# A change to a kernel

A Trainium2 kernel in raw Bass. Each change is traced through the code before it is run; then its result is given, and at the end why.

## The inputs

The reference program's inputs, by name, type and shape:

~~~text
x: float32 [64, 128, 128]
ctx_1024: float32 [64, 77, 128]
fside_BxSxS2_0: float32 [64, 128, 77]
mask_BxSxS2_ff0: float32 [64, 128, 77]
L0_attn_w_qkv: float32 [384, 128]
L0_attn_w_swiglu: float32 [256, 128]
L0_attn_w_out: float32 [128, 128]
L0_xattn_Wq: float32 [128, 128]
L0_xattn_bq: float32 [128]
L0_xattn_Wk: float32 [128, 128]
L0_xattn_bk: float32 [128]
L0_xattn_Wv: float32 [128, 128]
L0_xattn_bv: float32 [128]
L0_xattn_Wo: float32 [128, 128]
L0_xattn_bo: float32 [128]
L0_ffn_router_w: float32 [8, 128]
L0_ffn_expert_bias: float32 [8]
L0_ffn_w1: float32 [8, 256, 128]
L0_ffn_w3: float32 [8, 256, 128]
L0_ffn_w2: float32 [8, 128, 256]
L0_ffn_sw1: float32 [2, 256, 128]
L0_ffn_sw3: float32 [2, 256, 128]
L0_ffn_sw2: float32 [2, 128, 256]
L1_attn_W_in: float32 [128, 512]
L1_attn_b_in: float32 [512]
L1_attn_conv_w: float32 [256, 1, 4]
L1_attn_conv_b: float32 [256]
L1_attn_x_proj_w: float32 [256, 48]
L1_attn_dt_proj_w: float32 [16, 256]
L1_attn_dt_bias: float32 [256]
L1_attn_A_log: float32 [256, 16]
L1_attn_D_param: float32 [256]
L1_attn_W_out: float32 [256, 128]
L1_attn_b_out: float32 [128]
L1_xattn_Wq: float32 [128, 1024]
L1_xattn_bq: float32 [1024]
L1_xattn_Wk: float32 [128, 1024]
L1_xattn_bk: float32 [1024]
L1_xattn_Wv: float32 [128, 1024]
L1_xattn_bv: float32 [1024]
L1_xattn_Wo: float32 [1024, 128]
L1_xattn_bo: float32 [128]
L1_xattn_ln_gamma: float32 [128]
L1_xattn_ln_beta: float32 [128]
L1_ffn_w_gate: float32 [512, 128]
L1_ffn_w_up: float32 [512, 128]
L1_ffn_w_down: float32 [128, 512]
~~~

## The kernel

This version passes the check below. Parts that the changes do not touch are left out, as marked.

~~~python
from contextlib import ExitStack
import numpy as np
import concourse.bass as bass
from concourse import mybir
F32 = mybir.dt.float32
BF16 = mybir.dt.bfloat16
U32 = mybir.dt.uint32
ALU = mybir.AluOpType
ACT = mybir.ActivationFunctionType
AX = mybir.AxisListType
ds = bass.ds
B, T, D = 64, 128, 128
S2 = 77
GB = 4
NG = B // GB
GT = GB * T
ROW = D + 2
REGION = B * T
LONGEST = B * T // GT
TILES = 2 * B * T // GT + 7
FILL_ROWS = 16
FILLS = 33
EARLY = 3
NO_ROW = 1e6
# ... lines 25 to 60 stand in the diff
                for name in WEIGHTS[phase]:
                    sp.dma_start(core.w[name][:], core.ins[name]).then_inc(core.landed[phase].sem, 16)
        @block.scalar
        def _(act):
            for g in range(EARLY):
                act.dma_start(core.x[:, g * GB:(g + 1) * GB, :],
                              core.ins["x"][g * GB:(g + 1) * GB, :, :].rearrange("b t d -> t b d")
                              ).then_inc(core.x_early[g].sem, 16)
        @block.gpsimd
        def _(pool):
            nc.gpsimd.memset(core.fill[:, :, 0:D], 0.0)
            nc.gpsimd.memset(core.fill[:, :, D], NO_ROW)
            nc.gpsimd.memset(core.fill[:, :, D + 1], 0.0)
            nc.gpsimd.memset(core.minus_half[:, :], -0.5)
            nc.gpsimd.memset(core.euler[:, :], float(np.e))
# ... lines 76 to 120 stand in the diff
    with ExitStack() as ctx:
        def sb(name, shape, dt=F32):
# ... lines 123 to 132 stand in the diff
        q_ms = sb("a_q_ms", [128, GB])
# ... lines 134 to 154 left out
        x_in = sig("a_x_in", 16)
# ... lines 156 to 181 left out
        th_g_ready = sig("a_th_g_ready")
# ... lines 183 to 196 stand in the diff
                if g > EARLY:
                    sp.wait_ge(x_in.sem, x_in.at(g - EARLY, 0))
                sp.dma_start(x[:, g * GB:(g + 1) * GB, :],
                             core.ins["x"][g * GB:(g + 1) * GB, :, :].rearrange("b t d -> t b d")
                             ).then_inc(x_in.sem, 16)
            for phase in "bmsc":
                for name in WEIGHTS[phase]:
                    sp.dma_start(core.w[name][:], core.ins[name]).then_inc(core.landed[phase].sem, 16)
            for n in range(FILLS):
# ... lines 206 to 211 stand in the diff
                pool.wait_ge(x_squared.sem, x_squared.at(g, 1))
# ... lines 213 to 248 left out
        def _(act):
# ... lines 250 to 312 left out
            def step(g):
# ... lines 314 to 326 left out
                    tanh_g(g)
# ... lines 328 to 333 stand in the diff
                dve.wait_ge(w_ready.sem, w_ready.at(g, 1))
# ... lines 335 to 339 left out
            def mean_y(g):
                dve.wait_ge(den_ready.sem, den_ready.at(g, 1))
                nc.vector.reciprocal(den[:, :], den[:, :]).then_inc(y_steps.sem, 1)
# ... lines 343 to 362 left out
            def add_up(g):
                here = x[:, g * GB:(g + 1) * GB, :]
                dve.wait_ge(o_ready.sem, o_ready.at(g, 1))
                nc.vector.scalar_tensor_tensor(here, here, 2.0, o_ps[:, :, :], ALU.mult,
# ... lines 367 to 373 stand in the diff
                if on(g - 1):
                    hidden(g - 1)
                if on(g + 1):
                    mean_y(g + 1)
# ... lines 378 to 383 stand in the diff
                pe.wait_ge(x_normed.sem, x_normed.at(g, 1))
# ... lines 385 to 391 left out
            def project(g, bank, which, done):
# ... lines 393 to 396 left out
                last.then_inc(done.sem, 1)
# ... lines 398 to 469 left out
            pe.wait_ge(core.landed["a"].sem, core.landed["a"].value)
            over_periods(step)
def phase_cross0(core):
# ... lines 473 to 476 left out
    slots, v_slots = 5, 6
    with ExitStack() as ctx:
        def sb(name, shape, dt=F32):
# ... lines 480 to 489 stand in the diff
        side_sum = sb("b_side_sum", [128, slots, S2])
# ... lines 491 to 509 left out
        loaded = sig("b_loaded", 48)
# ... lines 511 to 531 left out
        x_steps = sig("b_x_steps", 2)
        def on(i, k):
            return not isinstance(i, int) or 0 <= i + k < B
# ... lines 535 to 547 stand in the diff
                             ).then_inc(loaded.sem, 16)
                if behind(i, slots):
                    sp.wait_ge(side_ready.sem, side_ready.at(i - slots, 1))
                for n, name in enumerate(("fside", "mask")):
                    sp.dma_start(side[:, s, n, :], core.ins[name][ds(i, 1), :, :].rearrange("a t s -> (a t) s")
# ... lines 553 to 558 stand in the diff
                pool.wait_ge(top_ready.sem, top_ready.at(i, 1))
                nc.gpsimd.tensor_tensor(p[:, s, :, :], p[:, s, :, :],
                                        top[:, s, :].unsqueeze(2).broadcast_to([128, heads, S2]),
                                        ALU.subtract).then_inc(lowered.sem, 1)
            def divide(i, s):
                pool.wait_ge(norm_steps.sem, norm_steps.at(i, 2))
                nc.gpsimd.tensor_tensor(p[:, s, :, :], p[:, s, :, :],
                                        norm[:, s, :].unsqueeze(2).broadcast_to([128, heads, S2]),
                                        ALU.mult).then_inc(p_normed.sem, 1)
            def add_side(i, s):
                pool.wait_ge(loaded.sem, loaded.at(i, 48))
                if behind(i, slots):
                    pool.wait_ge(biased.sem, biased.at(i - slots, 1))
                nc.gpsimd.tensor_tensor(side_sum[:, s, :], side[:, s, 0, :], side[:, s, 1, :],
                                        ALU.add).then_inc(side_ready.sem, 1)
            def add_bo(i, s):
                pool.wait_ge(x_normed.sem, x_normed.at(i, 1))
                nc.gpsimd.tensor_tensor(x[:, ds(i, 1), :].rearrange("p a d -> p (a d)"), xs[:, s, :],
                                        core.w["b_bo"][:, :], ALU.add).then_inc(bo_added.sem, 1)
            def step(i, s):
                if on(i, 3):
                    lower(i + 3, (s + 3) % slots)
                if on(i, 2):
                    divide(i + 2, (s + 2) % slots)
                if on(i, 5):
                    add_side(i + 5, s)
                    add_bo(i + 5, s)
            around(pool, step)
        @block.scalar
        def _(act):
# ... lines 589 to 623 left out
            def step(i, s):
# ... lines 625 to 635 left out
# ... lines 636 to 641 stand in the diff
# ... lines 642 to 651 left out
            def values(i, s):
# ... lines 653 to 656 left out
                own = v_own[:, i % v_slots, :].rearrange("p (j r c) -> p j r c", j=per, r=quads)[:, :, :, 0:dk]
# ... lines 658 to 670 left out
            def sums(i, s):
# ... lines 672 to 674 left out
                nc.vector.reciprocal(norm[:, s, :], norm[:, s, :]).then_inc(norm_steps.sem, 1)
            def leave(i, s):
# ... lines 677 to 679 left out
                nc.vector.tensor_tensor(here, y_ps, here, ALU.add).then_inc(x_steps.sem, 1)
                dve.wait_ge(x_steps.sem, x_steps.at(i, 1))
                nc.vector.bn_stats(core.stats[:, ds(i, 1), :].rearrange("p a s -> p (a s)"),
                                   here).then_inc(x_steps.sem, 1)
            def step(i, s):
# ... lines 685 to 690 left out
                if on(i, 5):
# ... lines 692 to 697 stand in the diff
# ... lines 698 to 701 left out
            def project(i, s):
                pe.wait_ge(xT_ready.sem, xT_ready.at(i, 1))
                pe.wait_ge(loaded.sem, loaded.at(i, 48))
# ... lines 705 to 773 left out
def phase_moe(core):
    nc = core.nc
    with ExitStack() as ctx:
        table = [ctx.enter_context(nc.sbuf_tensor(f"m_table{n}", [128, TILES], U32)) for n in range(2)]
        core.y_dram = nc.dram_tensor("m_y_scratch", [2 * B * T, D], F32, kind="Internal").ap()
        route_and_share(core, table)
        run_experts(core, table, core.y_dram)
def route_and_share(core, table):
    nc = core.nc
    x = core.x
    shared_units, routed, top_k = 4, 8, 2
    slots = 5
    with ExitStack() as ctx:
        def sb(name, shape, dt=F32):
# ... lines 788 to 800 stand in the diff
        xs = sb("m_xs", [128, slots, top_k, GB, ROW])
# ... lines 802 to 812 left out
        gap = sb("m_pair_gap", [128, GB])
# ... lines 814 to 817 left out
        index = sb("m_index", [128, slots, top_k * GB], U32)
# ... lines 819 to 847 left out
# ... lines 848 to 854 stand in the diff
        downed = sig("m_downed")
        left = sig("m_left")
# ... lines 857 to 865 stand in the diff
                if g >= slots:
                    all_scattered(pool, g - slots)
                nc.gpsimd.tensor_copy(xs[:, g % slots, :, :, D], core.w["m_ids"][:, :, g * GB:(g + 1) * GB]
                                      ).then_inc(ids_set.sem, 1)
            def power(g):
                pool.wait_ge(route_steps.sem, route_steps.at(g, 10))
                nc.gpsimd.tensor_tensor(gap[:, :], core.euler[:, 0:GB], gap[:, :], ALU.pow).then_inc(powered.sem, 1)
# ... lines 873 to 1144 left out
def run_experts(core, table, y_dram):
    nc = core.nc
    halves = 2
    x_slots, w_slots, y_slots = 5, 3, 5
    with ExitStack() as ctx:
        def sb(name, shape, dt=F32):
# ... lines 1151 to 1163 stand in the diff
        silu = sb("e_silu", [128, halves, GT])
        h = sb("e_h", [128, 2, halves, GT])
        y = sb("e_y", [128, y_slots, GB, D])
        index = sb("e_index", [128, y_slots, GB], U32)
# ... lines 1168 to 1171 left out
        x_in = [sig(f"e_x_in{n}", 16) for n in range(x_slots)]
        w_in = [sig(f"e_w_in{n}", 16) for n in range(w_slots)]
# ... lines 1174 to 1177 left out
        h_ready = sig("e_h_ready", halves)
# ... lines 1179 to 1192 stand in the diff
                first = sp.value_load(table[0][0:1, t:t + 1], min_val=0, max_val=8 * REGION)
                owner = sp.value_load(table[1][0:1, t:t + 1], min_val=0, max_val=7)
# ... lines 1195 to 1210 stand in the diff
                pool.wait_ge(indexed.sem, indexed.at(t, 1))
                pool.wait_ge(y_ready.sem, y_ready.at(t, 1))
                for j in range(GB):
                    nc.gpsimd.indirect_dma_start(
                        y_dram[:, :], bass.IndirectOffsetOnAxis(index[:, t % y_slots, j:j + 1], 0),
                        y[:, t % y_slots, j, :], None, bounds_check=2 * B * T - 1,
                        oob_is_err=False).then_inc(scattered[t % y_slots].sem, 16)
            for t in range(TILES - y_slots, TILES):
                all_scattered(pool, t)
        @block.scalar
        def _(act):
            def copy_xT(t):
                act.wait_ge(x_turned.sem, x_turned.at(t, 1))
                if t >= 2:
                    act.wait_ge(up_ready.sem, up_ready.at(t - 2, halves))
                nc.scalar.activation(xT[:, t % 2, :], turn_ps[:, :], ACT.Copy).then_inc(xT_ready.sem, 1)
            def open_gate(t, n):
                act.wait_ge(up_ready.sem, up_ready.at(t, n + 1))
                if t >= 1:
                    act.wait_ge(h_ready.sem, h_ready.at(t - 1, n + 1))
                nc.scalar.activation(silu[:, n, :], g_ps[:, n, :], ACT.Silu).then_inc(silu_ready.sem, 1)
            copy_xT(0)
            for t in range(TILES):
                if t + 1 < TILES:
                    copy_xT(t + 1)
                for n in range(halves):
                    open_gate(t, n)
        @block.vector
        def _(dve):
            def take_index(t):
                landed(dve, x_in, t)
                if t >= y_slots:
                    all_scattered(dve, t - y_slots)
                nc.vector.tensor_copy(index[:, t % y_slots, :], xg[:, t % x_slots, :, D]).then_inc(indexed.sem, 1)
            def hidden(t, n):
                dve.wait_ge(silu_ready.sem, silu_ready.at(t, n + 1))
                if t >= 2:
                    dve.wait_ge(downed.sem, downed.at(t - 2, 1))
                nc.vector.tensor_tensor(h[:, t % 2, n, :], silu[:, n, :], u_ps[:, n, :],
                                        ALU.mult).then_inc(h_ready.sem, 1)
            def weigh(t):
                dve.wait_ge(downed.sem, downed.at(t, 1))
                for j in range(GB):
                    last = nc.vector.tensor_scalar(y[:, t % y_slots, j, :], o_ps[:, t % 2, j * D:(j + 1) * D],
                                                   xg[:, t % x_slots, j, D + 1:D + 2], None, ALU.mult)
                last.then_inc(y_ready.sem, 1)
            for t in range(TILES):
                take_index(t)
                hidden(t, 0)
                if t >= 1:
                    weigh(t - 1)
                hidden(t, 1)
            weigh(TILES - 1)
# ... lines 1264 to 1301 left out
def phase_scan(core):
# ... lines 1303 to 1305 left out
    deep = 4
# ... lines 1307 to 1313 left out
    def turn_of(g, n):
        return g * len(inline) + inline.index(n)
# ... lines 1316 to 1319 left out
    with ExitStack() as ctx:
        def sb(name, shape, dt=F32):
# ... lines 1322 to 1331 stand in the diff
        conv_bias = sb("s_conv_bias", [128, halves])
        early = sb("s_early", [128, halves, taps - 1])
        skip_w = sb("s_skip_w", [128, halves, 128])
        shift = sb("s_shift", [128, B])
# ... lines 1336 to 1350 left out
        read = sb("s_read", [128, deep, halves, GT])
# ... lines 1352 to 1354 left out
        state = ps("s_state_ps", [128, halves, GT])
# ... lines 1356 to 1363 stand in the diff
        fold_laid = sig("s_fold_laid", 4)
# ... lines 1365 to 1376 left out
        folded = sig("s_first_folded", 9)
        rooted = sig("s_first_rooted")
# ... lines 1379 to 1414 left out
        x_steps = sig("s_x_steps")
# ... lines 1416 to 1426 left out
        core.vp_dram = nc.dram_tensor("c_vp_scratch", [B * S2, 16 * 128], F32, kind="Internal").ap()
        lot_in = [sig(f"s_lot_in{n}", 16) for n in range(lot_slots)]
        core.lot_out = [sig(f"s_lot_out{n}", 16) for n in range(stages)]
# ... lines 1430 to 1445 left out
        def lot_width(j):
            return min(128, B * S2 - 128 * j)
# ... lines 1448 to 1451 left out
        def head_rows(h):
# ... lines 1453 to 1460 stand in the diff
                if g >= deep:
# ... lines 1462 to 1468 stand in the diff
                                 ).then_inc(slot.sem, 16)
# ... lines 1470 to 1474 left out
            def load_b(g, c):
# ... lines 1476 to 1478 left out
                own = slice(per_chunk * c, per_chunk * (c + 1))
                sp.dma_start(b_sb[:, own, :].rearrange("p n t -> p (n t)"),
                             bc_dram[ds(g, 1), own, :].rearrange("a n t -> a (n t)").broadcast_to(
                                 [128, per_chunk * GT])).then_inc(b_in[c].sem, 16)
            def load_c(g, c):
                slot = c_in[c % 2]
                if c >= 2:
                    sp.wait_ge(read_out.sem, read_out.at(g, inline_upto(per_chunk * (c - 1))))
                    sp.wait_ge(aside_read.sem, aside_read.at(g, aside_upto(per_chunk * (c - 1))))
# ... lines 1488 to 1494 stand in the diff
                                 [128, per_chunk * GT])).then_inc(slot.sem, 16)
# ... lines 1496 to 1504 left out
            def load_lot(j):
                slot = lot_in[j % lot_slots]
                if j >= lot_slots:
                    sp.wait_ge(lot_made.sem, lot_made.at(parts * (j - lot_slots) + parts - 1, 1))
                    sp.wait_ge(slot.sem, slot.at(j // lot_slots, 0))
# ... lines 1510 to 1522 left out
            for g in range(NG):
# ... lines 1524 to 1542 left out
                store_lots(g + 1, 0, 1)
# ... lines 1544 to 1549 stand in the diff
            nc.gpsimd.memset(one_part[:, :], 1.0 / D).then_inc(fold_begun.sem, 1)
# ... lines 1551 to 1566 left out
            def fix_conv(g, s):
# ... lines 1568 to 1570 left out
                first = conv[:, :, :, 0:taps - 1]
# ... lines 1572 to 2185 left out
def phase_cross1(core):
# ... lines 2187 to 2195 left out
    with ExitStack() as ctx:
        def sb(name, shape, dt=F32):
# ... lines 2198 to 2207 stand in the diff
# ... lines 2208 to 2227 left out
        loaded = sig("c_loaded", 16)
# ... lines 2229 to 2243 left out
        inner_eps = sig("c_inner_eps")
# ... lines 2245 to 2250 stand in the diff
        def on(i):
            return 0 <= i < B
        def over_steps(step):
            for i in range(-begin, B + 2):
# ... lines 2255 to 2262 left out
        for i in range(-begin, B + 2):
# ... lines 2264 to 2268 left out
            for kind, what in here:
# ... lines 2270 to 2284 stand in the diff
                stored = min(units, (((i + 1) * S2 - 1) // 128 + 1) * heads * 128 // 512)
                for n, out in enumerate(lot_out):
                    sp.wait_ge(out.sem, out.at(-(-(stored - n) // len(lot_out)), 0))
                slot = vp_in[i % vp_slots]
                if i >= vp_slots:
                    sp.wait_ge(y_ready.sem, y_ready.at(i - vp_slots, 1))
                    sp.wait_ge(slot.sem, slot.at(i // vp_slots, 0))
                whole = 128 * (lumps - 1)
                own = vp_dram[i * S2:(i + 1) * S2, :].rearrange("s (h d) -> (s h) d", d=128)
                sp.dma_start(vp[:, i % vp_slots, 0:lumps - 1, :],
                             own[0:whole, :].rearrange("(c p) d -> p c d", p=128)).then_inc(slot.sem, 16)
                sp.dma_start(vp[0:last_lump, i % vp_slots, lumps - 1, :], own[whole:rows, :]).then_inc(slot.sem, 16)
            def step(i):
                if (i + ahead_k + 3) % GB == 0 and on(i + ahead_k + 3):
                    load_group((i + ahead_k + 3) // GB)
                if on(i + ahead_v):
                    load_values(i + ahead_v)
            load_group(0)
            for name in WEIGHTS["q"]:
# ... lines 2304 to 2309 stand in the diff
                pool.wait_ge(x_normed.sem, x_normed.at(i, 1))
# ... lines 2311 to 2335 left out
            def first_root(g):
                own = slice(g * GB, (g + 1) * GB)
# ... lines 2338 to 2360 left out
        def _(act):
# ... lines 2362 to 2397 left out
            def step(i):
# ... lines 2399 to 2406 left out
                if on(i + 2):
# ... lines 2408 to 2413 stand in the diff
                for el in range(g * GB, (g + 1) * GB):
                    last = nc.vector.bn_stats(core.stats[:, el, :], x[:, el, :])
                last.then_inc(first_steps.sem, 1)
            def first_fold(g):
                dve.wait_ge(first_steps.sem, first_steps.at(g, 1))
                for el in range(g * GB, (g + 1) * GB):
                    last = nc.vector.bn_aggr(first_mv[:, el, :], core.stats[:, el, :])
                last.then_inc(first_steps.sem, 1)
            def normalise(i):
# ... lines 2423 to 2426 left out
                nc.vector.tensor_scalar(xs[:, i % 2, :], x[:, i, :], first_mv[:, i, 0:1], first_mv[:, i, 1:2],
                                        ALU.subtract, ALU.mult).then_inc(x_normed.sem, 1)
# ... lines 2429 to 2440 left out
            def sums(i):
# ... lines 2442 to 2447 left out
                nc.vector.reciprocal(norm[:, i % 2, :], norm[:, i % 2, :]).then_inc(norm_steps.sem, 1)
            def inner_sum(i):
# ... lines 2450 to 2455 left out
                nc.vector.bn_stats(inner_stats[:, :], inner[:, i % 2, :]).then_inc(inner_steps.sem, 1)
# ... lines 2457 to 2459 left out
            def inner_norm(i):
                dve.wait_ge(inner_rstd.sem, inner_rstd.at(i, 1))
                nc.vector.tensor_scalar(inner[:, i % 2, :], inner[:, i % 2, :], inner_mv[:, i % 2, 0:1],
                                        inner_mv[:, i % 2, 1:2], ALU.subtract,
# ... lines 2464 to 2470 stand in the diff
                    first_stats(el // GB + 2)
# ... lines 2472 to 2487 left out
            first_fold(0)
# ... lines 2489 to 2494 stand in the diff
                if number >= 2:
# ... lines 2496 to 2501 left out
            def make_key(u, n):
                g, h = u // GB, 4 * (u % GB) + n
                mine = key_no[(u, n)]
                pe.wait_ge(loaded.sem, loaded.at(g, 16))
# ... lines 2506 to 2538 left out
            def mix(i):
                slot = vp_in[i % vp_slots]
# ... lines 2541 to 2561 left out
def phase_quantised(core):
# ... lines 2563 to 2568 left out
    pairs = B // 2
    half_n = D // 2
    with ExitStack() as ctx:
        def sb(name, shape, dt=F32):
# ... lines 2573 to 2582 stand in the diff
# ... lines 2583 to 2601 left out
        stats = sb("q_stats", [128, GB, 6])
        mean = sb("q_mean", [128, GB])
        gap = sb("q_gap", [128, GB])
        spread = sb("q_spread", [128, GB])
        rstd = sb("q_rstd", [128, GB])
# ... lines 2607 to 2619 left out
        x_steps = sig("q_x_steps", 3)
# ... lines 2621 to 2644 left out
        def around(eng, step):
            for g in range(-2, 2):
                step(g)
            with eng.Fori(2, NG - 2) as g:
# ... lines 2649 to 2656 stand in the diff
                sp.wait_ge(result_ready.sem, result_ready.at(g, 1))
                sp.dma_start(core.out[ds(g * GB, GB), :, :].rearrange("b t d -> t b d"),
                             result[:, :, :]).then_inc(stored.sem, 16)
            sp.wait_ge(stored.sem, stored.at(NG - 1, 16))
        @block.gpsimd
        def _(pool):
            nc.gpsimd.memset(whole[:, :], to_whole)
            nc.gpsimd.memset(ones[:, :], 1.0).then_inc(ones_ready.sem, 1)
            def normalise(g):
# ... lines 2666 to 2668 left out
                nc.gpsimd.tensor_tensor(xs[:, :, :], x[:, ds(g * GB, GB), :],
                                        core.mean[:, ds(g * GB, GB)].unsqueeze(2).broadcast_to([128, GB, 128]),
                                        ALU.subtract).then_inc(x_centred.sem, 1)
# ... lines 2672 to 2679 left out
            def finish(g):
                mean_even, spread_even = stats[:, :, 1], stats[:, :, 2]
                mean_odd, spread_odd = stats[:, :, 4], stats[:, :, 5]
# ... lines 2683 to 2938 left out
def build(nc, ins, out):
    with ExitStack() as ctx:
        core = Core(nc, ctx, ins, out)
        core.x = core.sb("x", [128, B, 128])
# ... lines 2943 to 2948 stand in the diff
        core.neg_rate = core.sb("neg_rate", [128, 2, 16])
        core.rms_eps = core.sb("rms_eps", [128, 2 * GB])
        core.key_bias = core.sb("key_bias", [128, 16])
        core.folded = ctx.enter_context(nc.semaphore("folded"))
        core.rooted = ctx.enter_context(nc.semaphore("rooted"))
        core.rows_dram = nc.dram_tensor("m_rows_scratch", [FILLS * 128 * FILL_ROWS, ROW], F32, kind="Internal").ap()
        core.filled = Landed(ctx.enter_context(nc.semaphore("filled")), FILLS)
        core.x_early = [Landed(ctx.enter_context(nc.semaphore(f"x_early{g}")), 1) for g in range(EARLY)]
        core.w = {}
        core.landed = {phase: Landed(ctx.enter_context(nc.semaphore(f"weights_{phase}")), len(names))
                       for phase, names in WEIGHTS.items()}
        def place(phases, within):
            for phase in phases:
                for name in WEIGHTS[phase]:
                    keep = ctx if name == "ident" else within
                    core.w[name] = keep.enter_context(nc.sbuf_tensor(f"w_{name}", list(ins[name].shape), F32))
        place("sc", ctx)
        with ExitStack() as layer0:
            place("abm", layer0)
# ... lines 2968 to 2983 stand in the diff
        self.value = 16 * count
# ... lines 2985 to 3075 left out
~~~

## The check

Each version is built for the chip and then run in the instruction-level simulator with its race detector on. The run must end, and the outputs must be finite and agree with the reference within bounds. A version can fail by a data race, a semaphore race, a deadlock, NaN or inf, wrong values, a read of memory that it has not written, or a refusal by the build. The simulator fills memory that was never written with NaN and refuses most reads of bytes that still belong to an earlier tile. The race detector takes semaphore waits and drains, with what follows from them, as order. Queue order serves between TensorE's matmuls and transposes, except in the row-tile case below; on another engine it does not order a compute instruction's write after an earlier compute instruction's read, whatever the distance. It also counts as data races, when nothing orders them, two engines on one PSUM bank and 32-partition quadrant, reads included; two matmuls from different row tiles of one tiling mode into one bank and quadrant; and two Pool instructions in which different Q7 cores both read or both write the same 16 partitions, the cores being counted from each operand's start partition. A wait on an engine's compute instruction covers its earlier compute instructions. Most reads of SBUF or PSUM bytes last written under another tensor's name are refused, padding included.

## Change 1, to the kernel above

~~~diff
--- before.py
+++ after.py
@@ -25,36 +25,33 @@
 LN_EPS = 1e-5
 RMS_EPS = 1.1920929e-07
 class Signal:
-    def __init__(self, sem, per_pass=1, first=1):
+    def __init__(self, sem, per_pass):
         self.sem = sem
         self.per_pass = per_pass
-        self.first = first
     def at(self, done, k):
-        return done * self.per_pass + k + self.first
+        return done * self.per_pass + k
 def behind(i, n):
     return not isinstance(i, int) or i >= n
-def open_signals(nc, signals, landed):
-    with nc.Block() as block:
-        @block.sync
-        def _(sp):
-            for weights in landed:
-                sp.wait_ge(weights.sem, weights.value)
-            for signal in signals:
-                sp.sem_inc(signal.sem, 1)
-def close_signals(nc, signals):
-    with nc.Block() as block:
-        @block.gpsimd
-        def _(pool):
-            for signal in signals:
-                nc.gpsimd.sem_clear(signal.sem)
+def clear_spent(core, sp):
+    for signal in core.spent:
+        sp.sem_clear(signal.sem)
 class Core:
     def __init__(self, nc, ctx, ins, out):
         self.nc, self.ctx, self.ins, self.out = nc, ctx, ins, out
+        self.spent, self.spent_ctx = [], ExitStack()
+        self.own, self.own_ctx = [], ExitStack()
     def sb(self, name, shape, dt=F32):
         return self.ctx.enter_context(self.nc.sbuf_tensor(name, shape, dt))
+    def next_signals(self):
+        self.spent_ctx.close()
+        self.spent, self.spent_ctx = self.own, self.own_ctx
+        self.own, self.own_ctx = [], ExitStack()
+    def sig(self, name, per_pass=1):
+        self.own.append(Signal(self.own_ctx.enter_context(self.nc.semaphore(name)), per_pass))
+        return self.own[-1]
 def setup(core):
     nc = core.nc
-    with nc.Block() as block:
+    with nc.Block(no_gpsimd_drain=True) as block:
         @block.sync
         def _(sp):
             for phase in "a":
@@ -76,45 +73,40 @@
             nc.gpsimd.memset(core.ln_eps[:, :], LN_EPS)
             nc.gpsimd.memset(core.rms_eps[:, 0:GB], 4 * RMS_EPS)
             nc.gpsimd.memset(core.rms_eps[:, GB:2 * GB], RMS_EPS)
-def finish_statistics(core, name):
+def root_of_spread(core, act, name):
+    done = "abc".index(name)
+    act.wait_ge(core.folded, 8 * done + 4)
+    core.nc.scalar.activation(core.stat_root[:, :], core.rstd[:, :], ACT.Sqrt).then_inc(core.rooted, 1)
+def finish_statistics(core, dve, name):
     nc = core.nc
     half_n = D // 2
-    with ExitStack() as ctx:
-        gap, root, turn = (ctx.enter_context(nc.sbuf_tensor(f"{name}_{what}", [128, B], F32))
-                           for what in ("gap", "root", "newton"))
-        block = ctx.enter_context(nc.Block())
-        folded, rooted = core.folded, core.rooted
-        done = "abc".index(name)
-        mean_even, spread_even = core.stats[:, :, 1], core.stats[:, :, 2]
-        mean_odd, spread_odd = core.stats[:, :, 4], core.stats[:, :, 5]
-        @block.scalar
-        def _(act):
-            act.wait_ge(folded, 8 * done + 4)
-            nc.scalar.activation(root[:, :], core.rstd[:, :], ACT.Sqrt).then_inc(rooted, 1)
-        @block.vector
-        def _(dve):
-            nc.vector.tensor_tensor(gap[:, :], mean_even, mean_odd, ALU.subtract)
-            nc.vector.tensor_tensor(core.rstd[:, :], spread_even, spread_odd, ALU.add).then_inc(folded, 1)
-            nc.vector.tensor_tensor(core.mean[:, :], mean_even, mean_odd, ALU.add)
-            dve.wait_ge(folded, 8 * done + 1)
-            nc.vector.scalar_tensor_tensor(gap[:, :], gap[:, :], half_n / 2.0, gap[:, :],
-                                           ALU.mult, ALU.mult).then_inc(folded, 1)
-            dve.wait_ge(folded, 8 * done + 2)
-            nc.vector.tensor_tensor(core.rstd[:, :], core.rstd[:, :], gap[:, :], ALU.add).then_inc(folded, 1)
-            dve.wait_ge(folded, 8 * done + 3)
-            nc.vector.tensor_scalar(core.rstd[:, :], core.rstd[:, :], 1.0 / D, LN_EPS,
-                                    ALU.mult, ALU.add).then_inc(folded, 1)
-            nc.vector.tensor_scalar(core.mean[:, :], core.mean[:, :], 0.5, None, ALU.mult)
-            dve.wait_ge(rooted, done + 1)
-            nc.vector.reciprocal(root[:, :], root[:, :]).then_inc(folded, 1)
-            dve.wait_ge(folded, 8 * done + 5)
-            nc.vector.tensor_tensor(turn[:, :], core.rstd[:, :], root[:, :], ALU.mult).then_inc(folded, 1)
-            dve.wait_ge(folded, 8 * done + 6)
-            nc.vector.scalar_tensor_tensor(turn[:, :], turn[:, :], -0.5, root[:, :],
-                                           ALU.mult, ALU.mult).then_inc(folded, 1)
-            dve.wait_ge(folded, 8 * done + 7)
-            nc.vector.scalar_tensor_tensor(core.rstd[:, :], turn[:, :], 1.5, root[:, :],
-                                           ALU.add, ALU.mult).then_inc(folded, 1)
+    done = "abc".index(name)
+    folded = core.folded
+    gap, root, turn = core.stat_gap, core.stat_root, core.stat_turn
+    mean_even, spread_even = core.stats[:, :, 1], core.stats[:, :, 2]
+    mean_odd, spread_odd = core.stats[:, :, 4], core.stats[:, :, 5]
+    nc.vector.tensor_tensor(gap[:, :], mean_even, mean_odd, ALU.subtract)
+    nc.vector.tensor_tensor(core.rstd[:, :], spread_even, spread_odd, ALU.add).then_inc(folded, 1)
+    nc.vector.tensor_tensor(core.mean[:, :], mean_even, mean_odd, ALU.add)
+    dve.wait_ge(folded, 8 * done + 1)
+    nc.vector.scalar_tensor_tensor(gap[:, :], gap[:, :], half_n / 2.0, gap[:, :],
+                                   ALU.mult, ALU.mult).then_inc(folded, 1)
+    dve.wait_ge(folded, 8 * done + 2)
+    nc.vector.tensor_tensor(core.rstd[:, :], core.rstd[:, :], gap[:, :], ALU.add).then_inc(folded, 1)
+    dve.wait_ge(folded, 8 * done + 3)
+    nc.vector.tensor_scalar(core.rstd[:, :], core.rstd[:, :], 1.0 / D, LN_EPS,
+                            ALU.mult, ALU.add).then_inc(folded, 1)
+    nc.vector.tensor_scalar(core.mean[:, :], core.mean[:, :], 0.5, None, ALU.mult)
+    dve.wait_ge(core.rooted, done + 1)
+    nc.vector.reciprocal(root[:, :], root[:, :]).then_inc(folded, 1)
+    dve.wait_ge(folded, 8 * done + 5)
+    nc.vector.tensor_tensor(turn[:, :], core.rstd[:, :], root[:, :], ALU.mult).then_inc(folded, 1)
+    dve.wait_ge(folded, 8 * done + 6)
+    nc.vector.scalar_tensor_tensor(turn[:, :], turn[:, :], -0.5, root[:, :],
+                                   ALU.mult, ALU.mult).then_inc(folded, 1)
+    dve.wait_ge(folded, 8 * done + 7)
+    nc.vector.scalar_tensor_tensor(core.rstd[:, :], turn[:, :], 1.5, root[:, :],
+                                   ALU.add, ALU.mult).then_inc(folded, 1)
 def phase_aft(core):
     nc = core.nc
     x = core.x
@@ -123,10 +115,9 @@
             return ctx.enter_context(nc.sbuf_tensor(name, shape, dt))
         def ps(name, shape, dt=F32):
             return ctx.enter_context(nc.psum_tensor(name, shape, dt))
-        signals = []
+        core.next_signals()
         def sig(name, per_pass=1):
-            signals.append(Signal(ctx.enter_context(nc.semaphore(name)), per_pass))
-            return signals[-1]
+            return core.sig(name, per_pass)
         square = sb("a_square", [128, 3, GB, 128])
         x_ms = sb("a_x_ms", [128, GB])
         k_ms = sb("a_k_ms", [128, GB])
@@ -183,14 +174,13 @@
         h_steps = sig("a_h_steps", 2)
         o_ready = sig("a_o_ready")
         added = sig("a_added")
+        measured = sig("a_measured")
         def on(g):
             return 0 <= g < NG
         def over_periods(step):
             for g in range(-4, NG + 1):
                 step(g)
-        open_signals(nc, signals, [])
-        ctx.callback(close_signals, nc, signals)
-        block = ctx.enter_context(nc.Block())
+        block = ctx.enter_context(nc.Block(no_gpsimd_drain=True))
         @block.sync
         def _(sp):
             for g in range(EARLY, NG):
@@ -206,6 +196,8 @@
                 own = slice(n * 128 * FILL_ROWS, (n + 1) * 128 * FILL_ROWS)
                 sp.dma_start(core.rows_dram[own, :].rearrange("(p r) d -> p (r d)", r=FILL_ROWS),
                              core.fill[:, :, :].rearrange("p r d -> p (r d)")).then_inc(core.filled.sem, 16)
+            clear_spent(core, sp)
+            sp.wait_ge(core.landed["b"].sem, core.landed["b"].value)
         @block.gpsimd
         def _(pool):
             def x_rms_of(g):
@@ -328,6 +320,7 @@
                 if on(g + 2):
                     tanh_q(g + 2)
             over_periods(step)
+            root_of_spread(core, act, "a")
         @block.vector
         def _(dve):
             def weigh(g):
@@ -367,7 +360,8 @@
                                                ALU.add).then_inc(added.sem, 1)
                 dve.wait_ge(added.sem, added.at(g, 1))
                 for j in range(GB):
-                    nc.vector.bn_stats(core.stats[:, g * GB + j, :], x[:, g * GB + j, :])
+                    last = nc.vector.bn_stats(core.stats[:, g * GB + j, :], x[:, g * GB + j, :])
+                last.then_inc(measured.sem, 1)
             def step(g):
                 if on(g + 1):
                     weigh(g + 1)
@@ -378,6 +372,8 @@
                 if on(g - 1):
                     add_up(g - 1)
             over_periods(step)
+            dve.wait_ge(measured.sem, measured.at(NG - 1, 1))
+            finish_statistics(core, dve, "a")
         @block.tensor
         def _(pe):
             def turn_x(g):
@@ -480,10 +476,9 @@
             return ctx.enter_context(nc.sbuf_tensor(name, shape, dt))
         def ps(name, shape, dt=F32):
             return ctx.enter_context(nc.psum_tensor(name, shape, dt))
-        signals = []
+        core.next_signals()
         def sig(name, per_pass=1):
-            signals.append(Signal(ctx.enter_context(nc.semaphore(name)), per_pass))
-            return signals[-1]
+            return core.sig(name, per_pass)
         shift = sb("b_shift", [128, B])
         ctxT = sb("b_ctxT", [128, slots, S2])
         side = sb("b_side", [128, slots, 2, S2])
@@ -535,13 +530,12 @@
         def around(eng, step):
             for i in range(-6, B + 1):
                 step(i, i % slots)
-        open_signals(nc, signals, [core.landed["b"]])
-        ctx.callback(close_signals, nc, signals)
-        block = ctx.enter_context(nc.Block())
+        block = ctx.enter_context(nc.Block(no_gpsimd_drain=True))
         @block.sync
         def _(sp):
             def load(i, s):
-                sp.wait_ge(loaded.sem, loaded.at(i, 0))
+                if behind(i, 1):
+                    sp.wait_ge(loaded.sem, loaded.at(i, 0))
                 if behind(i, slots):
                     sp.wait_ge(projected.sem, projected.at(i - slots, 1))
                 sp.dma_start(ctxT[:, s, :], core.ins["ctxT"][:, ds(i, 1), :].rearrange("p a s -> p (a s)")
@@ -553,6 +547,9 @@
                                  ).then_inc(loaded.sem, 16)
             for i in range(B):
                 load(i, i % slots)
+            clear_spent(core, sp)
+            sp.wait_ge(core.landed["m"].sem, core.landed["m"].value)
+            sp.wait_ge(core.filled.sem, core.filled.value)
         @block.gpsimd
         def _(pool):
             def lower(i, s):
@@ -636,6 +633,7 @@
                 if on(i, 0):
                     copy_c(i, s)
             around(act, step)
+            root_of_spread(core, act, "b")
         @block.vector
         def _(dve):
             nc.vector.scalar_tensor_tensor(shift[:, :], core.mean[:, :], -1.0, core.rstd[:, :],
@@ -692,6 +690,8 @@
                     keys(i + 5, s)
                     values(i + 5, s)
             around(dve, step)
+            dve.wait_ge(x_steps.sem, x_steps.at(B - 1, 2))
+            finish_statistics(core, dve, "b")
         @block.tensor
         def _(pe):
             def turn_x(i, s):
@@ -788,13 +788,9 @@
             return ctx.enter_context(nc.sbuf_tensor(name, shape, dt))
         def ps(name, shape, dt=F32):
             return ctx.enter_context(nc.psum_tensor(name, shape, dt))
-        signals, landings = [], []
+        core.next_signals()
         def sig(name, per_pass=1):
-            signals.append(Signal(ctx.enter_context(nc.semaphore(name)), per_pass))
-            return signals[-1]
-        def from_zero(name, per_pass):
-            landings.append(Signal(core.ctx.enter_context(nc.semaphore(name)), per_pass, 0))
-            return landings[-1]
+            return core.sig(name, per_pass)
         ones = sb("m_ones", [128, 128])
         which = sb("m_which", [128, top_k, GB * routed])
         shift = sb("m_shift", [128, B])
@@ -848,7 +844,7 @@
         counted = sig("m_counted")
         placed = sig("m_placed")
         place_steps = sig("m_place_steps", 4)
-        scattered = [from_zero(f"m_scattered{n}", 16 * top_k * GB) for n in range(slots)]
+        scattered = [sig(f"m_scattered{n}", 16 * top_k * GB) for n in range(slots)]
         up_ready = sig("m_up_ready", shared_units)
         silu_ready = sig("m_silu_ready", shared_units)
         h_ready = sig("m_h_ready", shared_units)
@@ -857,9 +853,10 @@
         table_steps = sig("m_table_steps", 9)
         def all_scattered(eng, g):
             eng.wait_ge(scattered[g % slots].sem, scattered[g % slots].at(g // slots, 16 * top_k * GB))
-        open_signals(nc, signals, [core.landed["m"], core.filled])
-        ctx.callback(close_signals, nc, signals + landings)
-        block = ctx.enter_context(nc.Block())
+        block = ctx.enter_context(nc.Block(no_gpsimd_drain=True))
+        @block.sync
+        def _(sp):
+            clear_spent(core, sp)
         @block.gpsimd
         def _(pool):
             def set_ids(g):
@@ -1151,13 +1148,9 @@
             return ctx.enter_context(nc.sbuf_tensor(name, shape, dt))
         def ps(name, shape, dt=F32):
             return ctx.enter_context(nc.psum_tensor(name, shape, dt))
-        signals, landings = [], []
+        core.next_signals()
         def sig(name, per_pass=1):
-            signals.append(Signal(ctx.enter_context(nc.semaphore(name)), per_pass))
-            return signals[-1]
-        def from_zero(name, per_pass):
-            landings.append(Signal(core.ctx.enter_context(nc.semaphore(name)), per_pass, 0))
-            return landings[-1]
+            return core.sig(name, per_pass)
         xg = sb("e_xg", [128, x_slots, GB, ROW])
         w = sb("e_w", [128, w_slots, 3 * halves, 128])
         xT = sb("e_xT", [128, 2, GT])
@@ -1179,14 +1172,12 @@
         downed = sig("e_downed")
         indexed = sig("e_indexed")
         y_ready = sig("e_y_ready")
-        scattered = [from_zero(f"e_scattered{n}", 16 * GB) for n in range(y_slots)]
+        scattered = [sig(f"e_scattered{n}", 16 * GB) for n in range(y_slots)]
         def landed(eng, slots, t):
             eng.wait_ge(slots[t % len(slots)].sem, slots[t % len(slots)].at(t // len(slots), 16))
         def all_scattered(eng, t):
             eng.wait_ge(scattered[t % y_slots].sem, scattered[t % y_slots].at(t // y_slots, 16 * GB))
-        open_signals(nc, signals, [])
-        ctx.callback(close_signals, nc, signals + landings)
-        block = ctx.enter_context(nc.Block())
+        block = ctx.enter_context(nc.Block(no_gpsimd_drain=True))
         @block.sync
         def _(sp):
             for t in range(TILES):
@@ -1195,16 +1186,19 @@
                 if t >= x_slots:
                     sp.wait_ge(x_turned.sem, x_turned.at(t - x_slots, 1))
                     sp.wait_ge(y_ready.sem, y_ready.at(t - x_slots, 1))
-                sp.wait_ge(x_in[t % x_slots].sem, x_in[t % x_slots].at(t // x_slots, 0))
+                    sp.wait_ge(x_in[t % x_slots].sem, x_in[t % x_slots].at(t // x_slots, 0))
                 sp.dma_start(xg[:, t % x_slots, :, :],
                              core.rows_dram[ds(first, GT), :].rearrange("(b p) d -> p b d", b=GB)
                              ).then_inc(x_in[t % x_slots].sem, 16)
                 if t >= w_slots:
                     sp.wait_ge(downed.sem, downed.at(t - w_slots, 1))
-                sp.wait_ge(w_in[t % w_slots].sem, w_in[t % w_slots].at(t // w_slots, 0))
+                    sp.wait_ge(w_in[t % w_slots].sem, w_in[t % w_slots].at(t // w_slots, 0))
                 sp.dma_start(w[:, t % w_slots, :, :],
                              core.ins["m_we"][ds(owner, 1), :, :, :].rearrange("a p n d -> (a p) n d")
                              ).then_inc(w_in[t % w_slots].sem, 16)
+            clear_spent(core, sp)
+            sp.wait_ge(core.landed["s"].sem, core.landed["s"].value)
+            sp.wait_ge(core.landed["c"].sem, core.landed["c"].value)
         @block.gpsimd
         def _(pool):
             for t in range(TILES):
@@ -1322,10 +1316,9 @@
             return ctx.enter_context(nc.sbuf_tensor(name, shape, dt))
         def ps(name, shape, dt=F32):
             return ctx.enter_context(nc.psum_tensor(name, shape, dt))
-        signals = []
+        core.next_signals()
         def sig(name, per_pass=1):
-            signals.append(Signal(ctx.enter_context(nc.semaphore(name)), per_pass))
-            return signals[-1]
+            return core.sig(name, per_pass)
         tap_w = core.w["s_taps"]
         decay_rate = sb("s_decay_rate", [128, halves, states])
         tap_sum = sb("s_tap_sum", [128, halves])
@@ -1356,8 +1349,7 @@
         y_ps = ps("s_y_ps", [128, halves, GT])
         f_ps = ps("s_f_ps", [128, 2, GT])
         f0_ps, f1_ps = f_ps[:, 0, :], f_ps[:, 1, :]
-        gap = sb("s_first_gap", [128, B])
-        root = sb("s_first_root", [128, B])
+        gap, root = core.stat_gap, core.stat_root
         batches = (range(0, 1), range(1, 3), range(3, NG))
         y_in = [[sig(f"s_y_in{k}{n}", 16) for n in range(deep)] for k in range(2)]
         fold_begun = sig("s_fold_begun", 4)
@@ -1453,8 +1445,7 @@
             return slice(64 * (h % 2), 64 * (h % 2 + 1))
         def quad_of(w, k, m):
             return w[:, fold_blocks * m + 4 * k:fold_blocks * m + 4 * k + 4, :].rearrange("p h d -> p (h d)")
-        open_signals(nc, signals, [core.landed["s"], core.landed["c"]])
-        block = ctx.enter_context(nc.Block())
+        block = ctx.enter_context(nc.Block(no_gpsimd_drain=True))
         @block.sync
         def _(sp):
             def load_y(g):
@@ -1462,7 +1453,8 @@
                     sp.wait_ge(combined.sem, combined.at(g - deep, 2))
                 for k in range(2):
                     slot = y_in[k][g % deep]
-                    sp.wait_ge(slot.sem, slot.at(g // deep, 0))
+                    if g >= deep:
+                        sp.wait_ge(slot.sem, slot.at(g // deep, 0))
                     first = k * B * T + g * GT
                     sp.dma_start(read[:, g % deep, k, :].rearrange("p (b d) -> p b d", b=GB),
                                  core.y_dram[first:first + GT, :].rearrange("(b p) d -> p b d", b=GB)
@@ -1488,7 +1480,8 @@
                 elif behind(g, 1):
                     sp.wait_ge(read_out.sem, read_out.at(g - 1, inline_upto(per_chunk * (c + 3))))
                     sp.wait_ge(aside_read.sem, aside_read.at(g - 1, aside_upto(per_chunk * (c + 3))))
-                sp.wait_ge(slot.sem, slot.at(g, 16 * (c // 2)))
+                if c >= 2 or behind(g, 1):
+                    sp.wait_ge(slot.sem, slot.at(g, 16 * (c // 2)))
                 own = slice(states + per_chunk * c, states + per_chunk * (c + 1))
                 sp.dma_start(c_sb[:, c % 2, :, :].rearrange("p n t -> p (n t)"),
                              bc_dram[ds(g, 1), own, :].rearrange("a n t -> a (n t)").broadcast_to(
@@ -1544,6 +1537,7 @@
                 if g + 1 < NG:
                     load_c(g + 1, 1)
             store_lots(NG, 1, states)
+            clear_spent(core, sp)
         @block.gpsimd
         def _(pool):
             nc.gpsimd.memset(centre[:, :], -1.0 / D).then_inc(fold_begun.sem, 1)
@@ -2198,10 +2192,9 @@
             return ctx.enter_context(nc.sbuf_tensor(name, shape, dt))
         def ps(name, shape, dt=F32):
             return ctx.enter_context(nc.psum_tensor(name, shape, dt))
-        signals = []
+        core.next_signals()
         def sig(name, per_pass=1):
-            signals.append(Signal(ctx.enter_context(nc.semaphore(name)), per_pass))
-            return signals[-1]
+            return core.sig(name, per_pass)
         ctxT = sb("c_ctxT", [128, 2, GB * S2])
         xs = sb("c_xs", [128, 2, 128])
         xT = sb("c_xT", [128, xT_slots, 128])
@@ -2245,6 +2238,7 @@
         inner_rstd = sig("c_inner_rstd")
         scaled = sig("c_scaled", 2)
         summed = sig("c_summed")
+        measured = sig("c_measured")
         first_steps = sig("c_first_steps", 2)
         first_eps = sig("c_first_eps")
         first_rstd = sig("c_first_rstd")
@@ -2270,15 +2264,15 @@
                 {"key": key_no, "x": x_no}[kind][what] = front
                 front += 1
             plan[i] = (here[:1], here[1:3], here[3:])
-        open_signals(nc, signals, [core.landed["c"]])
-        block = ctx.enter_context(nc.Block())
+        block = ctx.enter_context(nc.Block(no_gpsimd_drain=True))
         @block.sync
         def _(sp):
             def load_group(g):
                 if g >= 2:
                     done = key_no[((g - 2) * GB + GB - 1, 3)]
                     sp.wait_ge(front_ready.sem, front_ready.at(done, 1))
-                sp.wait_ge(loaded.sem, loaded.at(g, 0))
+                if g >= 1:
+                    sp.wait_ge(loaded.sem, loaded.at(g, 0))
                 sp.dma_start(ctxT[:, g % 2, :], core.ins["ctxT"][:, g * GB:(g + 1) * GB, :].rearrange(
                     "p a s -> p (a s)")).then_inc(loaded.sem, 16)
             def load_values(i):
@@ -2304,6 +2298,8 @@
                 sp.dma_start(core.w[name][:], core.ins[name]).then_inc(core.landed["q"].sem, 16)
             for i in range(-begin, B + 2):
                 step(i)
+            clear_spent(core, sp)
+            sp.wait_ge(core.landed["q"].sem, core.landed["q"].value)
         @block.gpsimd
         def _(pool):
             def keep(i):
@@ -2408,6 +2404,7 @@
                     exp(i + 2)
                 take(late)
             over_steps(step)
+            root_of_spread(core, act, "c")
         @block.vector
         def _(dve):
             def first_stats(g):
@@ -2464,7 +2461,7 @@
                                         ALU.mult).then_inc(inner_steps.sem, 1)
             def measure(i):
                 dve.wait_ge(summed.sem, summed.at(i, 1))
-                nc.vector.bn_stats(core.stats[:, i, :], x[:, i, :])
+                nc.vector.bn_stats(core.stats[:, i, :], x[:, i, :]).then_inc(measured.sem, 1)
             def step(i):
                 el = i + ahead_x
                 if el >= 0 and on(el + 2 * GB) and el % GB == 0:
@@ -2489,6 +2486,8 @@
             first_stats(1)
             first_fold(1)
             over_steps(step)
+            dve.wait_ge(measured.sem, measured.at(B - 1, 1))
+            finish_statistics(core, dve, "c")
         @block.tensor
         def _(pe):
             def follow(number):
@@ -2573,10 +2572,9 @@
             return ctx.enter_context(nc.sbuf_tensor(name, shape, dt))
         def ps(name, shape, dt=F32):
             return ctx.enter_context(nc.psum_tensor(name, shape, dt))
-        signals = []
+        core.next_signals()
         def sig(name, per_pass=1):
-            signals.append(Signal(ctx.enter_context(nc.semaphore(name)), per_pass))
-            return signals[-1]
+            return core.sig(name, per_pass)
         ones = sb("q_ones", [128, 128])
         ident16 = sb("q_ident16", [128, 128], BF16)
         w_sum = sb("q_w_sum", [128, 3])
@@ -2649,8 +2647,7 @@
                 step(g)
             for g in range(NG - 2, NG + 2):
                 step(g)
-        open_signals(nc, signals, [core.landed["q"]])
-        block = ctx.enter_context(nc.Block())
+        block = ctx.enter_context(nc.Block(no_gpsimd_drain=True))
         @block.sync
         def _(sp):
             for g in range(NG):
@@ -2943,6 +2940,9 @@
         core.stats = core.sb("stats", [128, B, 6])
         core.mean = core.sb("mean", [128, B])
         core.rstd = core.sb("rstd", [128, B])
+        core.stat_gap = core.sb("stat_gap", [128, B])
+        core.stat_root = core.sb("stat_root", [128, B])
+        core.stat_turn = core.sb("stat_turn", [128, B])
         core.minus_half = core.sb("minus_half", [128, B])
         core.euler = core.sb("euler", [128, 32])
         core.ln_eps = core.sb("ln_eps", [128, 1])
@@ -2968,16 +2968,15 @@
             core.fill = layer0.enter_context(nc.sbuf_tensor("fill", [128, FILL_ROWS, ROW], F32))
             core.ident, core.upper = core.w["ident"], core.w["upper"]
             setup(core)
-            run_phase(core, "a", phase_aft)
-            run_phase(core, "b", phase_cross0)
+            phase_aft(core)
+            phase_cross0(core)
             phase_moe(core)
         phase_scan(core)
         place("q", ctx)
-        run_phase(core, "c", phase_cross1)
+        phase_cross1(core)
         phase_quantised(core)
-def run_phase(core, name, phase):
-    phase(core)
-    finish_statistics(core, name)
+        core.spent_ctx.close()
+        core.own_ctx.close()
 class Landed:
     def __init__(self, sem, count):
         self.sem = sem
~~~

### Trace

1. The hunks, in order.
- `Signal`: `first` goes, so counts start at 0. `open_signals` and `close_signals` go; `clear_spent`, `next_signals` and `Core.sig` arrive. `setup` gets `no_gpsimd_drain=True`.
- `finish_statistics` loses its block and runs on the phase's VectorE queue, with the Sqrt in `root_of_spread` on ScalarE. Scratch moves to `stat_gap`, `stat_root`, `stat_turn`.
- `phase_aft`: new `a_measured`; SP tail clears and waits for `landed["b"]`.
- `phase_cross0`: first `loaded` wait guarded; SP tail waits for `landed["m"]` and `filled`; DVE waits on `x_steps`.
- `route_and_share`: `from_zero` becomes `sig`; a new SP stream holds only `clear_spent`.
- `run_experts`: slot waits move under the guards; SP tail waits for `landed["s"]` and `landed["c"]`.
- `phase_scan`: `gap`, `root` become the shared tensors; guards in `load_y` and `load_c`; clear at the tail.
- `phase_cross1`: `c_measured`; guard in `load_group`; wait for `landed["q"]`.
- `phase_quantised`: `open_signals` goes, no clear.
- `build`: three [128, 64] fp32 tensors; `run_phase` goes.

2. Dropping `first`. Before, every signal started at 1 and `at` added 1; now both are 0, so each wait names the same increment. `scattered` already had `first` 0. `x_in`: g=3 has no wait, g=4 waits `at(1, 0)` = 16, g=15 waits 192 after twelve DMAs. One DMA is in flight at a time, so the counts are unambiguous.

3. The guards. `b_loaded` (48 per pass): i=0 would wait for 0 and is skipped; i=1 waits 48, i=63 waits 3024. `e_x_in`: t=0..4 would wait for 0; t=5 waits 16 on slot 0; t=38 (TILES = 32+7 = 39) waits 7·16 = 112 on slot 3, after loads at t = 3, 8, …, 33. `e_w_in`: t=3 waits 16. `load_y`: g<4 gives `g // deep` = 0. `load_c`: only g=0 with c<2 gives 0. `load_group`: only g=0. Each skipped wait had target 0.

4. Semaphore lifetime. `next_signals` closes the set from two phases back. Phase a has an empty spent list. Phase b clears a's set; route clears b's; experts clears route's; scan clears experts'; cross1 clears scan's. Quantised allocates after scan's set is released, and cross1 cleared that set. Is a clear concurrent with a use? The spent set stays allocated in `spent_ctx` during the clearing block, so no current signal shares its number, and any reuse comes at least one block boundary later. `core.lot_out` (scan's set) is waited on in cross1's `load_values` on SP, and `clear_spent` follows those waits on the same sequencer. At i=63, stored = min(units, 39·heads/4); with 16 heads that is 156, covering all 39 lots, so the stores are awaited before the clear. Other users of `lot_out` are left out.

5. Software-DMA semaphores. The Trainium skill, DMA: Bandwidth & Descriptors, says a DMA semaphore must be 0 at first use. `scattered` now comes from `sig`, whose numbers are either never used before or cleared in an earlier block, so it starts at 0. Are its increments finished before the clear? In `run_experts` the tail loop waits `all_scattered` for t=34..38, all five slots at full count, and the clear comes in scan's tail. Route's tail is left out.

6. Removed `open_signals` waits. `landed["b"]` moves to a's tail, after its DMAs are issued. `landed["m"]` and `filled` move to b's tail, `"s"` and `"c"` to experts' tail, `"q"` to cross1's tail after its issue loop. Each precedes the block end in front of the consuming phase. `filled` needs 33·16 = 528 from the 33 fills. All six waits survive.

7. Statistics in phase a. `last.then_inc(measured.sem, 1)` fires once per group, and `measured.at(15, 1)` = 16. A wait on an engine's compute instruction covers its earlier compute instructions, so all 64 `bn_stats` precede the reads of `core.stats`. Inside, `folded` runs 1 to 8 for done=0: target 1 covers the `gap` write, 2 covers the `mean` write before its halving, ScalarE waits 4, DVE waits `rooted` 1 and then overwrites `root`. The final `rstd` write follows ScalarE's read through `rooted`. The halved `mean` is covered by `folded` 5. ScalarE's wait sits after all its steps, and DVE's wait for `rooted` after all of its own, so no cycle forms.

8. Statistics in phase b. `core.mean` and `core.rstd` are now rewritten inside the block that reads them. DVE reads them in the `shift` instruction; `x_steps.at(63, 2)` = 128 is the last `bn_stats` and covers that earlier read. ScalarE reads `core.rstd` per element when normalising. The printed chain: `project` waits `xT_ready(i)`, `add_bo` waits `x_normed(i)`, and `leave(63)` reads `y_ps`, which depends on element 63's projection. The normalising lines and `leave`'s waits are left out. The `x_normed` producer of element 63 lies upstream of `leave(63)`, which puts those reads ahead of 128. `folded` runs 9 to 16 and `rooted` reaches 2.

9. Statistics in phase c. `measure(i)` increments once per element, target 64. `first_stats` and `first_fold` write and read `core.stats` earlier on DVE, covered by that wait. Normalising uses `first_mv`, not `core.mean`. `folded` runs 17 to 24. The Sqrt needs another table set; the Trainium skill, ScalarE: Activation LUTs, says the compiler places the load.

10. Shared scratch. `stat_gap` and `stat_root` are first written in phase a's fold, under one name throughout. Scan uses them two blocks after b's fold; its lines are left out, and its former tensors were fresh, so it writes before reading. Growth is 768 B per partition, less 512 B in scan.

11. `no_gpsimd_drain=True`. Which Pool accesses relied on the block-end drain? In `setup` the Pool memsets of `fill`, `minus_half`, `euler`, `ln_eps` and `rms_eps` carry no `then_inc`. In phase a, SP's fill DMA reads `core.fill` with no semaphore from Pool, and the `open_signals` block between them is gone. The only order is the end of `setup`'s block. If the option drops the drain of Pool's datapath, that read is unordered and is a data race. If it drops only the wait for Pool's DMA queue, the memsets stay ordered, and the scatters are covered by `all_scattered`. The Trainium skill does not say which. No printed line decides it, and no printed line shows a fault that holds under both readings.

12. Weighing. Counts, guards, moved weight waits and clears close on printed lines. The riskiest new access that closes is the rewrite of `core.mean` and `core.rstd` in phase b, closed by `dve.wait_ge(x_steps.sem, x_steps.at(B - 1, 2))`. Open risks rank as follows: the unsignalled `setup` memsets of step 11 (data race, met first if real), then a clear against route's unseen scatter tail or recycled `scattered` numbers (semaphore race). Neither follows from printed lines, so the forecast is a pass with moderate confidence.

Verdict before the run: it passes the check (chance of passing: 57 in 100).

### Result

The version failed with a data race.

~~~text
RaceCondition: Single-core race (core 0)
READ(rms_eps) without proper synchronization with prior op WRITE(rms_eps) which is Pool instruction #12, but this READ is only synchronized with Pool instructions through #4.
Prior Instruction I-71 :  PL Memset out=[dt.float32@rms_eps_set+4:[[8, 128], [1, 4]]] mode=Const constant=872415232 
Current Instruction I-193 :  PL TensorTensor wait:S[a_x_squared]>=1 out=[dt.float32@a_x_ms_set:[[4, 128], [1, 4]]] in=[dt.float32@a_x_ms_set:[[4, 128], [1, 4]], dt.float32@rms_eps_set+4:[[8, 128], [1, 4]]] op=AluOpType.add  update:S[a_x_eps]++1
~~~

## Trying a fix

Step 11: I-71, Pool instruction #12, is the `rms_eps[:, 0:GB]` memset; I-193, phase a's Pool add, is ordered only through #4. `no_gpsimd_drain=True` in `setup` is the fault: its memsets carry no increment. Restoring that one drain covers every constant and reader.

~~~diff
--- before.py
+++ after.py
@@ -52,5 +52,5 @@
 def setup(core):
     nc = core.nc
-    with nc.Block(no_gpsimd_drain=True) as block:
+    with nc.Block() as block:
         @block.sync
         def _(sp):
~~~

The drain at the end of `setup` completes all its Pool memsets before phase a starts, so `rms_eps`, `fill`, `euler` and the others are ordered for every engine. No count or space changes. The phases keep `no_gpsimd_drain=True`; a left-out Pool tail, such as route's scatters, or an unawaited increment before `clear_spent` could still show a second race. The printed Pool work of the phases is signalled and awaited, which favours a pass. Chance of passing: 66 in 100.

The patched version stopped with an error in the simulator.

~~~text
RuntimeError: Attempt to update semaphore #213 q_scalar_begun but it's being used by a software dma
~~~

### A second try, on top of the first

The run shows the first fault gone; another one that it hid now shows. `q_scalar_begun` of the quantised phase received semaphore #213, which the simulator holds as a software DMA's. Pool's `indirect_dma_start` increments `scattered` in `run_experts`, and the `m_scattered` signals likely serve likewise. The change replaced `from_zero`, which allocated them in `core.ctx` for the whole kernel, with `sig`, which allocates in `own_ctx`. `next_signals` frees route's set at scan and the experts' set at cross1, so an engine signal can inherit such a number. `clear_spent` zeroes the count but evidently does not end the software-DMA use, a point step 5 missed. Which of the ten numbers was #213 is not printed. Both lists must keep their numbers to the end of the kernel, while remaining in the set to clear.

~~~diff
--- before.py
+++ after.py
@@ -49,4 +49,7 @@
     def sig(self, name, per_pass=1):
         self.own.append(Signal(self.own_ctx.enter_context(self.nc.semaphore(name)), per_pass))
+        return self.own[-1]
+    def scatter_sig(self, name, per_pass):
+        self.own.append(Signal(self.ctx.enter_context(self.nc.semaphore(name)), per_pass))
         return self.own[-1]
 def setup(core):
@@ -845,5 +848,5 @@
         placed = sig("m_placed")
         place_steps = sig("m_place_steps", 4)
-        scattered = [sig(f"m_scattered{n}", 16 * top_k * GB) for n in range(slots)]
+        scattered = [core.scatter_sig(f"m_scattered{n}", 16 * top_k * GB) for n in range(slots)]
         up_ready = sig("m_up_ready", shared_units)
         silu_ready = sig("m_silu_ready", shared_units)
@@ -1173,5 +1176,5 @@
         indexed = sig("e_indexed")
         y_ready = sig("e_y_ready")
-        scattered = [sig(f"e_scattered{n}", 16 * GB) for n in range(y_slots)]
+        scattered = [core.scatter_sig(f"e_scattered{n}", 16 * GB) for n in range(y_slots)]
         def landed(eng, slots, t):
             eng.wait_ge(slots[t % len(slots)].sem, slots[t % len(slots)].at(t // len(slots), 16))
~~~

Numbers held by `core.ctx` are never handed out again, so no engine signal can inherit one. Counts from 0 and the clears stay as they ran. The new risk is space: ten semaphores stay taken while two phases' sets are live, most tightly where scan's and cross1's meet, and the allocator may run out. A left-out software DMA or a late race in the quantised phase could also show. The earlier phases issued without complaint. Chance of passing: 76 in 100.

The patched version passed the check.

The second run, with the drain alone restored, no longer shows the race, and the last run passes with both repairs; the second repair was not run alone, and nothing was run on a chip. The patch cures: `setup` drains Pool, and the ten `scattered` numbers are not handed out again. It gives up the missing drain in `setup` and the recycling of those ten. The first try misnames I-71 as "the `rms_eps[:, 0:GB]` memset"; offset 4 and 2^-23 make it `rms_eps[:, GB:2 * GB]`. The second guesses, as "likely", how left-out lines use `m_scattered`.

## Why change 1 failed

The check takes waits and drains as order. The first message shows that queue order on Pool does not order a read after an earlier write. Before the change, the default end of the `setup` block stood between the memsets and their readers, and the `open_signals` block followed it.

The second run gives a second rule: the simulator refuses an engine's update of a semaphore that it still holds as a software DMA's. Zeroing the count with `sp.sem_clear` in `clear_spent` did not release #213 from that use. Before the change, `from_zero` took these semaphores from `core.ctx`, so their numbers were not reused.

Harm on a chip is not settled for the first fault. The Trainium skill, GPSIMD Engine Reference, reports stale reads between consecutive Pool instructions only across different Q7 cores. Here each core rereads its own partitions, so for this pair the message is stricter than the page. SP's DMA out of `core.fill` is a read through another engine's queue, and with nothing awaiting the memsets' completion it could take stale bytes; no run shows that. For the second fault, what a chip would do was not run either.

The trace in hindsight. Step 11 reached the place: the memsets "carry no `then_inc`" and "The only order is the end of `setup`'s block." It then offered a second reading, "If it drops only the wait for Pool's DMA queue", which no printed line supports. Step 12 let that reading carry the verdict: "Neither follows from printed lines, so the forecast is a pass".

The printed code pointed the other way. The option is named `no_gpsimd_drain`, the check lets queue order serve by name only on TensorE, and the diff also removes `open_signals`. With eight unsignalled writes and no remaining order, the forecast should have been a data race.

Step 11 followed only SP's read of `core.fill` and did not consider Pool reading its own constants; the line that reads `rms_eps` is left out, but `power` prints a Pool read of `core.euler`.

Step 5 asked only whether a recycled `scattered` number starts at 0 and whether its increments end before the clear, and step 4 only whether a clear meets a use. Neither asked who receives a software DMA's number next, which stopped the second run. Step 12 did list "recycled `scattered` numbers", but as a semaphore race against a clear.

Step 1 lists the option for `setup` only, though every phase block gets it. Step 10's "two blocks after" should be three: route, experts, scan. Step 6's "All six waits survive" misses a seventh: `open_signals` in `phase_cross1` waited for `landed["c"]` again, and that repeat is dropped. Step 12 says that the clears "close on printed lines", though step 4 leaves other users of `lot_out` unseen and step 5 leaves route's tail unseen.

To carry over. When a change adds `no_gpsimd_drain=True` to a block or removes the block after it, list every Pool access there and look for a wait, on it or, for a compute instruction, on a later Pool compute instruction, or a drain before the first access that conflicts with it, Pool's own included. If a Pool compute instruction has none, and no left-out line can hold one, forecast a data race. When a change recycles semaphores, do not let an engine's signal inherit one that Pool's DMAs increment: in this simulator a cleared count does not free it for an engine.
